# A change to a kernel

A Trainium2 kernel in Tile. Each change is traced through the code before it is run; then its result is given, and at the end why.

## The inputs

From the reference program:

~~~python
kernel_name = 'mk_seq_postln_d1_jaxref_r8_8416f4'
_drawn_inputs = setup_inputs
def setup_inputs(seed: int=0):
    np.random.seed(seed)
    _w = jnp.asarray
    def _L0_attn_setup():
        import jax, jax.numpy as jnp
        import numpy as np
        INFTY_APPROX = 1e+30
        ROTARY_BASE = 10000.0
        D_HEAD = 128
        def rope(x, base=ROTARY_BASE):
            *_, length, width = x.shape
            half = width // 2
            positions = jnp.arange(length)[:, None].astype(jnp.float32)
            ang_freqs = jnp.power(base, -jnp.arange(half) / half)[None, :]
            radians = positions * ang_freqs
            cos = jnp.cos(radians).astype(x.dtype)[None, None]
            sin = jnp.sin(radians).astype(x.dtype)[None, None]
            even, odd = jnp.split(x, 2, axis=-1)
            return jnp.concatenate([even * cos - odd * sin, even * sin + odd * cos], axis=-1)
        key = jax.random.key(seed)
        ks = jax.random.split(key, 5)
        B, T, M, H, D = (2, 256, 128, 8, D_HEAD)
        x = jax.random.normal(ks[0], (B, T, M), dtype=jnp.float32)
        scale = M ** (-0.5)
        wq = jax.random.normal(ks[1], (M, H, D), dtype=jnp.float32) * scale
        wk = jax.random.normal(ks[2], (M, H, D), dtype=jnp.float32) * scale
        wv = jax.random.normal(ks[3], (M, H, D), dtype=jnp.float32) * scale
        wo = jax.random.normal(ks[4], (H, D, M), dtype=jnp.float32) * scale
        return {'x': x, 'wq': wq, 'wk': wk, 'wv': wv, 'wo': wo}
    _L0_attn_in = _L0_attn_setup()
    def _L0_ffn_setup():
        import jax, jax.numpy as jnp
        import numpy as np
        EPS = 1e-12
        def rms_norm(t, gamma):
            n = jnp.maximum(jnp.linalg.norm(t, axis=-1, keepdims=True), EPS)
            scale = jnp.sqrt(jnp.asarray(t.shape[-1], t.dtype))
            return t / n * scale * gamma
        key = jax.random.key(seed)
        ks = jax.random.split(key, 4)
        b, s, d = (4, 512, 128)
        e, t = (8, 64)
        hidden = 4 * d
        return {'x': jax.random.normal(ks[0], (b, s, d), dtype=jnp.float32), 'gamma_x': jnp.ones((d,), dtype=jnp.float32), 'gamma_slot': jnp.ones((d,), dtype=jnp.float32), 'slot_embeds': jax.random.normal(ks[1], (e, t, d), dtype=jnp.float32), 'w1': jax.random.normal(ks[2], (d, hidden), dtype=jnp.float32) * (1.0 / np.sqrt(d)), 'w2': jax.random.normal(ks[3], (hidden, d), dtype=jnp.float32) * (1.0 / np.sqrt(hidden))}
    _L0_ffn_in = _L0_ffn_setup()
    _d = {'L0_attn_x': _L0_attn_in['x'], 'L0_attn_wq': _L0_attn_in['wq'], 'L0_attn_wk': _L0_attn_in['wk'], 'L0_attn_wv': _L0_attn_in['wv'], 'L0_attn_wo': _L0_attn_in['wo'], 'L0_ffn_gamma_x': _L0_ffn_in['gamma_x'], 'L0_ffn_gamma_slot': _L0_ffn_in['gamma_slot'], 'L0_ffn_slot_embeds': _L0_ffn_in['slot_embeds'], 'L0_ffn_w1': _L0_ffn_in['w1'], 'L0_ffn_w2': _L0_ffn_in['w2']}
    _x0 = _d['L0_attn_x']
    _d['L0_attn_x'] = jax.random.normal(jax.random.fold_in(jax.random.key(seed), 1), (8, 1024, 128), dtype=_x0.dtype)
    del _x0
    return _d
def setup_inputs(seed=0):
    import zlib
    import numpy as np
    out = dict(_drawn_inputs(seed))
    spreads = {'L0_ffn_gamma_x': (1.0, 0.2), 'L0_ffn_gamma_slot': (1.0, 0.2)}
    factors = {}
    for name, (base, spread) in spreads.items():
        noise = np.random.default_rng([zlib.crc32(name.encode()), seed]).standard_normal(out[name].shape)
        drawn = base * np.exp(spread * noise) if base else spread * noise
        out[name] = jnp.asarray(drawn.astype(out[name].dtype))
    for name, factor in factors.items():
        out[name] = (out[name] * factor).astype(out[name].dtype)
    return out
~~~

## The kernel

This version passes the check below. Lines that stand in the diff are not repeated here, as marked.

~~~python
from contextlib import ExitStack
import numpy as np
import concourse.bass as bass
import concourse.tile as tile
from concourse import mybir
from concourse._compat import with_exitstack
F32 = mybir.dt.float32
F32R = mybir.dt.float32r
BF16 = mybir.dt.bfloat16
AF = mybir.ActivationFunctionType
ALU = mybir.AluOpType
AX = mybir.AxisListType
B, T, M, H = 8, 1024, 128, 8
NB = T // 128
E, ET = 8, 64
HID = 512
@with_exitstack
def attn_ffn_kernel(ctx, tc, x, wq, wk, wv, wo, gamma_x, gamma_slot, slot_embeds, w1, w2,
                    cosd, sind, identd, maskd, out):
    nc = tc.nc
# ... lines 21 to 27 stand in the diff
    def mm(o, a, b, start, stop=False):
        PE.matmul(o, a, b, start=start, stop=stop, skip_group_check=True)
    def mm3(o, a, b, start, stop):
# ... lines 31 to 38 stand in the diff
        S.copy(hi, src)
        V.tensor_tensor(lo, src, f(hi), ALU.subtract)
    def split_p(src, hi, lo):
        S.copy(hi, src)
        G.tensor_tensor(lo, src, f(hi), ALU.subtract)
    ident = const([128, 128], F32, "ident")
    nc.sync.dma_start(ident, identd)
    identb = const([128, 128], BF16, "identb")
    maskb = const([128, 128], BF16, "maskb")
    V.tensor_copy(identb, ident)
    cos2 = const([128, T], F32, "cos2")
    sin2 = const([128, T], F32, "sin2")
    w1h, w1l = const([128, HID], F32R, "w1h"), const([128, HID], F32R, "w1l")
    w2h, w2l = const([128, 4, 128], F32R, "w2h"), const([128, 4, 128], F32R, "w2l")
    seh, sel = const([128, E * ET], F32R, "seh"), const([128, E * ET], F32R, "sel")
    wqk = [(const([128, H * 128], F32R, n + "h"), const([128, H * 128], F32R, n + "l")) for n in ("wq", "wk")]
    Wh, Wl = const([128, H * 128], F32R, "Wh"), const([128, H * 128], F32R, "Wl")
    mhalf = const([128, NB], F32, "mhalf")
# ... lines 57 to 66 stand in the diff
        return t
    xT = {}
    x0 = load_x(0)
    for i, (wsrc, scale) in enumerate(((wq, 1.0 / 128.0), (wk, None))):
        t = wp.tile([128, 2, T], F32, name=f"wload{i}", tag="rot" if i == 0 else "t2")
        t = t[:, 0, :]
        nc.sync.dma_start(t, wsrc.rearrange("m h d -> m (h d)"))
        if scale is not None:
            V.tensor_scalar(t, t, scale, None, ALU.mult)
        split_v(t, wqk[i][0], wqk[i][1])
    nc.sync.dma_start(cos2, cosd)
# ... lines 78 to 84 stand in the diff
        wot = wt[:, 2:4, :].rearrange("p a (b c) -> p (a b) c", c=128)
        wvT = fbuf("wvT")[:, 0:2, :].rearrange("p a c -> p (a c)")
        nc.scalar.dma_start(wvt, wv.rearrange("m h d -> m (h d)"))
        nc.scalar.dma_start(wot, wo.rearrange("h d m -> d h m"))
        for g in range(2):
            p = misc()
            for i in range(4):
                h = 4 * g + i
                PE.transpose(p[:, i * 128:(i + 1) * 128], wvt[:, h * 128:(h + 1) * 128], ident)
            V.tensor_copy(wvT[:, g * 512:(g + 1) * 512], p)
        for g in range(2):
            p = misc()
            for i in range(4):
                h = 4 * g + i
                mm(p[:, i * 128:(i + 1) * 128], wvT[:, h * 128:(h + 1) * 128], wot[:, h, :], i == 0, i == 3)
            split_v(p, Wh[:, g * 512:(g + 1) * 512], Wl[:, g * 512:(g + 1) * 512])
    def setup_ffn():
        fb = fbuf("fset")
        t = fb[:, 0, :]
        nc.sync.dma_start(t, w1)
        split_p(t, w1h, w1l)
        t = fb[:, 1, :].rearrange("p (n c) -> p n c", n=4)
        nc.sync.dma_start(t, w2.rearrange("(n p) d -> p n d", p=128))
        split_p(t, w2h, w2l)
        nc.sync.dma_start(gx, gamma_x.rearrange("(d o) -> d o", o=1))
        nc.sync.dma_start(gs, gamma_slot.rearrange("(d o) -> d o", o=1))
# ... lines 111 to 117 stand in the diff
        G.tensor_tensor(ss[:, 0:4], ss[:, 0:4], mhalf[:, 0:4], ALU.pow)
        for i in range(4):
            V.tensor_scalar(sq[:, i, :], se[:, i, :], ss[:, i:i + 1], None, ALU.mult)
# ... lines 121 to 127 stand in the diff
        split_p(s2, seh, sel)
# ... lines 129 to 148 stand in the diff
        hl = []
        def pe(g, st):
            if not hl:
                hl.append(wp.tile([128, T], F32R, name=f"xTh{b}", tag="xTh", bufs=1))
                hl.append(wp.tile([128, T], F32R, name=f"xTl{b}", tag="xTl", bufs=1))
                xT[b] = hl
            st.append(misc())
            for i in range(4):
                PE.transpose(st[0][:, i * 128:(i + 1) * 128], src()[:, 4 * g + i, :], ident)
        for g in range(2):
            st = []
            cs = slice(g * 512, (g + 1) * 512)
            at(t + g, lambda g=g, st=st: pe(g, st))
            at(t + g + 0.8, lambda cs=cs, st=st: S.copy(hl[0][:, cs], st[0]))
            at(t + g + 1.6, lambda cs=cs, st=st: V.tensor_tensor(hl[1][:, cs], st[0], f(hl[0])[:, cs], ALU.subtract))
    def proj(t0, t1, t2_, t3, b, h):
        hs = slice(h * 128, (h + 1) * 128)
        rt = []
        def pe(i, g, st):
            wh, wl = wqk[i]
            cs = slice(g * 512, (g + 1) * 512)
            st.append(misc())
            mm3(st[0], (wh[:, hs], wl[:, hs]), (xT[b][0][:, cs], xT[b][1][:, cs]), True, True)
        def rot(i, g, st):
            if not rt:
                rt.append(wp.tile([128, 2, T], F32, name=f"rot{b}_{h}", tag="rot", bufs=1))
                rt.append(wp.tile([128, 2, T], F32, name=f"t2{b}_{h}", tag="t2", bufs=1))
            cs = slice(g * 512, (g + 1) * 512)
            V.tensor_tensor(rt[0][:, i, cs], st[0], cos2[:, cs], ALU.mult)
            V.tensor_tensor(rt[1][:, i, cs], st[0], sin2[:, cs], ALU.mult)
        def dma():
            G.dma_start(rt[0][0:64], rt[1][64:128], accum_op=ALU.add)
            G.dma_start(rt[0][64:128], rt[1][0:64], accum_op=ALU.add)
        def shi(i, g):
            if (b, h) not in qk:
                qk[b, h] = (wp.tile([128, 2, T], F32R, name=f"qkh{b}_{h}", tag="qkh", bufs=2),
                            wp.tile([128, 2, T], F32R, name=f"qkl{b}_{h}", tag="qkl", bufs=2))
            cs = slice(g * 512, (g + 1) * 512)
            S.copy(qk[b, h][0][:, i, cs], rt[0][:, i, cs])
        def slo(i, g):
            hi, lo = qk[b, h]
            cs = slice(g * 512, (g + 1) * 512)
            G.tensor_tensor(lo[:, i, cs], rt[0][:, i, cs], f(hi)[:, i, cs], ALU.subtract)
        for n, (g, i) in enumerate(((0, 0), (0, 1), (1, 0), (1, 1))):
            st = []
            t = t0 + n * (t1 - t0) / 4
            at(t, lambda i=i, g=g, st=st: pe(i, g, st))
            at(t + 0.9, lambda i=i, g=g, st=st: rot(i, g, st))
            if n == 3:
                at(t + 2.4, dma)
            t = t2_ + n * (t3 - t2_) / 4
            at(t, lambda i=i, g=g: shi(i, g))
            at(t + 0.8, lambda i=i, g=g: slo(i, g))
    def uproj(t, b, h, g):
        cs = slice(h * 128, (h + 2) * 128)
        st = []
        def pe():
            st.append(misc())
            for i in range(2):
                js = slice((2 * g + i) * 128, (2 * g + i + 1) * 128)
                o = st[0][:, i * 256:(i + 1) * 256]
                mm(o, xT[b][0][:, js], Wh[:, cs], i == 0)
                mm(o, xT[b][0][:, js], Wl[:, cs], False)
                mm(o, xT[b][1][:, js], Wh[:, cs], False, True)
        def hi():
# ... lines 214 to 219 stand in the diff
        at(t, pe)
        at(t + 0.9, hi)
        at(t + 1.7, lo)
    def srows(t0, t1, b, h, c):
        k = 1 + c
        def row(i, t, dt):
            ib = 4 * c + i
            n = (ib + 1) * 128
            hn = n // k
            qs = slice(ib * 128, (ib + 1) * 128)
            w = max(hn, 256)
            p = []
            s = {}
            def pe(g):
                hi, lo = qk[b, h]
                p.append(misc())
                o = p[g][:, 0:w]
                ks = slice(g * hn, g * hn + w)
                mm(o, hi[:, 0, qs], hi[:, 1, ks], True)
                mm(o, hi[:, 0, qs], lo[:, 1, ks], False)
                mm(o, lo[:, 0, qs], hi[:, 1, ks], False, g < k - 1)
                if g == k - 1:
                    mm(p[g][:, hn - 128:hn], identb, maskb, False, True)
            def mx(g):
                if g == 0:
                    s["nm"] = wp.tile([128, 3], F32, name=f"nm{b}_{h}_{ib}", tag="nm", bufs=4)
                    s["l"] = wp.tile([128, 4], F32, name=f"l{b}_{h}_{ib}", tag="l", bufs=4)
                V.tensor_reduce(s["nm"][:, g:g + 1], p[g][:, 0:hn], AX.X, ALU.max, negate=True)
                if g == 1:
                    V.tensor_tensor(s["nm"][:, 2:3], s["nm"][:, 0:1], s["nm"][:, 1:2], ALU.min)
            def ex(g):
                if g == 0:
                    Pt[b, h, ib] = wp.tile([128, n], F32, name=f"P{b}_{h}_{ib}", tag=f"P{ib}", bufs=1)
                m = s["nm"][:, 2 * c:2 * c + 1]
                S.activation(Pt[b, h, ib][:, g * hn:(g + 1) * hn], p[g][:, 0:hn], AF.Exp, bias=m,
                             scale=1.0, accum_out=s["l"][:, g:g + 1])
            def rc():
                l = s["l"]
                if c:
                    V.tensor_tensor(l[:, 2:3], l[:, 0:1], l[:, 1:2], ALU.add)
                V.reciprocal(l[:, 3:4], l[:, 2 * c:2 * c + 1])
            def nrm():
                P = Pt[b, h, ib]
                G.tensor_scalar(P, P, s["l"][:, 3:4], 1.0, ALU.mult, ALU.mult)
            for g in range(k):
                at(t + g * dt / k, lambda g=g: pe(g))
                at(t + g * dt / k + 1.0, lambda g=g: mx(g))
            te = t + (k - 1) * dt / k + 1.9
            for g in range(k):
                at(te + 0.7 * g, lambda g=g: ex(g))
            te += 0.7 * k
            at(te + 0.4, rc)
            at(te + 0.8, nrm)
        wts = [max(2 * (4 * c + i + 1), 3) for i in range(4)]
        tot = float(sum(wts))
        t = t0
        for i in range(4):
# ... lines 277 to 290 stand in the diff
                c0 = 128 * i0
            s = {}
            def pe():
                s["p"] = misc()
                for slot, ib, j in blocks:
# ... lines 296 to 328 stand in the diff
            at(t + AVLAG, pm2)
# ... lines 330 to 571 stand in the diff
    prep_x(-30, 0, lambda: xs[0])
    proj(-28.0, -20.0, -16.0, -8.0, 0, 0)
    at(-20.0, setup_W)
    at(-5.0, setup_ffn)
    seq = [(b, h) for b in range(B) for h in range(H)]
    for n, (b, h) in enumerate(seq):
        t = n * TP
        if h == H - 3 and b + 1 < B:
            at(t, lambda b=b: xload(b + 1))
        if h == H - 2 and b + 1 < B:
            prep_x(t + 0.70 * TP, b + 1, lambda b=b: xs[b + 1])
        if n + 1 < len(seq):
            proj(t, t + 0.58 * TP, t + 0.64 * TP, t + 0.96 * TP, *seq[n + 1])
        if h % 2 == 0:
            for g, o in enumerate((0.27, 0.42, 0.55, 0.62)):
                uproj(t + o * TP, b, h, g)
        srows(t, t + 0.48 * TP, b, h, 0)
        srows(t + 0.5 * TP, t + 0.98 * TP, b, h, 1)
# ... lines 590 to 596 stand in the diff
        'L0_ffn_gamma_slot', 'L0_ffn_slot_embeds', 'L0_ffn_w1', 'L0_ffn_w2']
def _consts():
    f = np.arange(64, dtype=np.float32)
    freq = np.power(np.float32(10000.0), -f / np.float32(64)).astype(np.float32)
    rad = np.arange(T, dtype=np.float32)[None, :] * freq[:, None]
    c, s = np.cos(rad).astype(np.float32), np.sin(rad).astype(np.float32)
    cos2 = np.concatenate([c, c], 0)
    sin2 = np.concatenate([s, -s], 0)
    ident = np.eye(128, dtype=np.float32)
    i = np.arange(128)
    mask = np.where(i[None, :] > i[:, None], np.float32(-1e30), np.float32(0)).astype(mybir.dt.np(BF16))
    return {"cos2": cos2, "sin2": sin2, "identity": ident, "mask": mask}
def kernel(**inputs):
    import concourse.bacc as _bacc
    from concourse.bass_utils import run_bass_kernel_spmd as _run
    nc = _bacc.Bacc("TRN2", target_bir_lowering=False, num_devices=1)
    arrays, args = {}, []
    for name in _INS:
        a = np.ascontiguousarray(inputs[name])
        arrays[f"in_{name}"] = a
        args.append(nc.dram_tensor(f"in_{name}", a.shape, mybir.dt.from_np(a.dtype), kind="ExternalInput").ap())
    for name, a in _consts().items():
        a = np.ascontiguousarray(a)
        arrays[f"c_{name}"] = a
        args.append(nc.dram_tensor(f"c_{name}", a.shape, mybir.dt.from_np(a.dtype), kind="ExternalInput").ap())
    args.append(nc.dram_tensor("out_0", (B, T, M), F32, kind="ExternalOutput").ap())
    with tile.TileContext(nc, schedule_with_timeline_sim=True) as tc:
        attn_ffn_kernel(tc, *args)
    r = _run(nc, [arrays], core_ids=[0])
    return r.results[0]["out_0"]
~~~

## The check

Each version is built for the chip and then run in the instruction-level simulator with its race detector on. The run must end, and the outputs must be finite and agree with the reference within bounds. A version can fail by a data race, a semaphore race, a deadlock, NaN or inf, wrong values, a read of memory that it has not written, or a refusal by the build. The simulator fills memory that was never written with NaN and refuses most reads of bytes that still belong to an earlier tile. Tile gives a tile its slot at its first write; tiles of one tag take their slots in the order in which the code first writes them, while other ready work may be reordered; a deadlock over slots is found when the kernel is built.

## Change 1, to the kernel above

~~~diff
--- before.py
+++ after.py
@@ -21,7 +21,7 @@
     V, S, G, PE = nc.vector, nc.scalar, nc.gpsimd, nc.tensor
     cp = ctx.enter_context(tc.tile_pool(name="cp", bufs=1))
     wp = ctx.enter_context(tc.tile_pool(name="wp", bufs=1))
-    pm = ctx.enter_context(tc.tile_pool(name="pm", bufs=5, space=bass.MemoryType.PSUM))
+    pm = ctx.enter_context(tc.tile_pool(name="pm", bufs=6, space=bass.MemoryType.PSUM))
     ps = ctx.enter_context(tc.tile_pool(name="ps", bufs=1, space=bass.MemoryType.PSUM))
     def const(shape, dt, name):
         return cp.tile(shape, dt, name=name, tag=name)
@@ -31,8 +31,8 @@
         mm(o, a[0], b[0], start)
         mm(o, a[0], b[1], False)
         mm(o, a[1], b[0], False, stop)
-    def misc(dt=F32, name="pm"):
-        return pm.tile([128, 512], dt, name=name, tag="pm")
+    def misc(name="pm"):
+        return pm.tile([128, 512], F32, name=name, tag="pm")
     def f(t):
         return t.bitcast(F32)
     def split_v(src, hi, lo):
@@ -57,10 +57,8 @@
     G.memset(mhalf, -0.5)
     gx = const([128, 1], F32, "gx")
     gs = const([128, 1], F32, "gs")
-    t2h = [const([128, 512], F32R, f"t2h{i}") for i in range(2)]
-    t2l = [const([128, 512], F32R, f"t2l{i}") for i in range(2)]
-    for t in t2h + t2l:
-        V.memset(f(t)[:, 0:128], 0.0)
+    ones = const([128, 128], F32, "ones")
+    V.memset(ones, 1.0)
     def load_x(b):
         t = wp.tile([128, NB, 128], F32, name=f"x{b}", tag="x", bufs=1)
         nc.sync.dma_start(t, x[b].rearrange("(n p) d -> p n d", p=128))
@@ -78,7 +76,7 @@
     nc.sync.dma_start(sin2, sind)
     nc.sync.dma_start(maskb, maskd)
     def fbuf(name):
-        return wp.tile([128, 4, 512], F32, name=name, tag="fb", bufs=2)
+        return wp.tile([128, 4, 512], F32, name=name, tag="Ls", bufs=2)
     def setup_W():
         wt = fbuf("wt")
         wvt = wt[:, 0:2, :].rearrange("p a c -> p (a c)")
@@ -111,7 +109,7 @@
         se = fb[:, 2, :].rearrange("p (n c) -> p n c", n=4)
         nc.sync.dma_start(se, slot_embeds.rearrange("e t d -> (e t) d").rearrange("(n p) d -> p n d", p=128))
         sq = fb[:, 3, :].rearrange("p (n c) -> p n c", n=4)
-        ss = wp.tile([128, NB], F32, name="ss", tag="rs", bufs=2)
+        ss = wp.tile([128, NB], F32, name="ss", tag="ssw", bufs=1)
         V.tensor_tensor(sq, se, se, ALU.mult)
         V.tensor_reduce(ss[:, 0:4], sq, AX.X, ALU.add)
         V.tensor_scalar(ss[:, 0:4], ss[:, 0:4], 1e-24, 1.0 / 128.0, ALU.max, ALU.mult)
@@ -121,7 +119,7 @@
         p = misc()
         for i in range(4):
             PE.transpose(p[:, i * 128:(i + 1) * 128], sq[:, i, :], ident)
-        gg = wp.tile([128, 1], F32, name="gg", tag="nM", bufs=4)
+        gg = wp.tile([128, 1], F32, name="gg", tag="ssw2", bufs=1)
         V.tensor_tensor(gg, gx, gs, ALU.mult)
         s2 = fb[:, 2, :]
         V.tensor_scalar(s2, p, gg, None, ALU.mult)
@@ -129,20 +127,9 @@
     plan = []
     def at(t, fn):
         plan.append((t, len(plan), fn))
-    def combine(l, nm, n, key):
-        m = wp.tile([128, n], F32, name=f"cm{key}", tag="cm", bufs=2)
-        V.tensor_reduce(m, nm, AX.X, ALU.min)
-        e = wp.tile([128, n, 2], F32, name=f"ce{key}", tag="ce", bufs=2)
-        V.tensor_tensor(e, m[:, :, None].to_broadcast([128, n, 2]), nm, ALU.subtract)
-        S.activation(e, e, AF.Exp)
-        V.tensor_tensor(l, l, e, ALU.mult)
-        r = wp.tile([128, n], F32, name=f"cr{key}", tag="cr", bufs=2)
-        V.tensor_reduce(r, l, AX.X, ALU.add)
-        V.reciprocal(r, r)
-        V.tensor_tensor(e, e, r[:, :, None].to_broadcast([128, n, 2]), ALU.mult)
-        return e
     qk = {}
     u = {}
+    uf = {}
     Pt = {}
     Ot = {}
     def prep_x(t, b, src):
@@ -214,6 +201,9 @@
             u[b, h, g] = (wp.tile([128, 2, 256], F32R, name=f"uh{b}_{h}_{g}", tag=f"uh{g}", bufs=1),
                           wp.tile([128, 2, 256], F32R, name=f"ul{b}_{h}_{g}", tag=f"ul{g}", bufs=1))
             S.copy(u[b, h, g][0], st[0].rearrange("p (a c) -> p a c", a=2))
+            if g % 2:
+                uf[b, h, g] = wp.tile([128, 256], F32, name=f"uf{b}_{h}_{g}", tag=f"uf{g}", bufs=1)
+                S.copy(uf[b, h, g], st[0][:, 256:512])
         def lo():
             uh, ul = u[b, h, g]
             V.tensor_tensor(ul, st[0].rearrange("p (a c) -> p a c", a=2), f(uh), ALU.subtract)
@@ -277,14 +267,13 @@
             dt = (t1 - t0) * wts[i] / tot
             row(i, t, dt)
             t += dt
-    ctr = [0]
     def av(t0, t1, b, h, c):
         last = h == H - 1
         def group(jb, t):
             t2 = jb == 4 * c + 2
             if t2:
                 blocks = [(1, 4 * c + 3, jb + 1), (2, jb, jb), (3, 4 * c + 3, jb)]
-                c0 = 128
+                c0 = 256
             else:
                 i0 = max(0, jb - 4 * c)
                 blocks = [(i, 4 * c + i, jb) for i in range(i0, 4)]
@@ -296,33 +285,27 @@
                     PE.transpose(s["p"][:, slot * 128:(slot + 1) * 128], Pt[b, h, ib][:, j * 128:(j + 1) * 128],
                                  ident)
             def hi():
+                s["h"] = wp.tile([128, 512], F32R, name=f"Th{b}_{h}_{jb}", tag="Th", bufs=TB)
+                s["l"] = wp.tile([128, 512], F32R, name=f"Tl{b}_{h}_{jb}", tag="Tl", bufs=TB)
+                S.copy(s["h"][:, c0:512], s["p"][:, c0:512])
                 if t2:
-                    i = ctr[0] % 2
-                    ctr[0] += 1
-                    s["h"], s["l"] = t2h[i], t2l[i]
-                else:
-                    s["h"] = wp.tile([128, 512], F32R, name=f"Th{b}_{h}_{jb}", tag="Th", bufs=3)
-                    s["l"] = wp.tile([128, 512], F32R, name=f"Tl{b}_{h}_{jb}", tag="Tl", bufs=3)
-                S.copy(s["h"][:, c0:512], s["p"][:, c0:512])
+                    s["f"] = wp.tile([128, 128], F32, name=f"Tf{b}_{h}_{jb}", tag="Tf", bufs=2)
+                    S.copy(s["f"], s["p"][:, 128:256])
             def lo():
                 V.tensor_tensor(s["l"][:, c0:512], s["p"][:, c0:512], f(s["h"])[:, c0:512], ALU.subtract)
-            def acc(j, o0, s0, n, stop):
-                uh, ul = u[b, h - h % 2, j // 2]
-                us = slice((h % 2) * 128, (h % 2) * 128 + 128)
-                uh, ul = uh[:, j % 2, us], ul[:, j % 2, us]
-                o = Ot[b, c][:, o0:o0 + n]
-                ph, pl = s["h"], s["l"]
-                mm(o, uh, ph[:, s0:s0 + n], h == 0 and j == 0)
-                mm(o, ul, ph[:, s0:s0 + n], False)
-                mm(o, uh, pl[:, s0:s0 + n], False, stop)
             def pm2():
                 if (b, c) not in Ot:
                     Ot[b, c] = ps.tile([128, 512], F32, name=f"O{b}_{c}", tag=f"O{c}", bufs=1)
+                uh, ul = u[b, h - h % 2, jb // 2]
+                us = slice((h % 2) * 128, (h % 2) * 128 + 128)
+                uh, ul = uh[:, jb % 2, us], ul[:, jb % 2, us]
+                o = Ot[b, c][:, c0:512]
+                ph, pl = s["h"][:, c0:512], s["l"][:, c0:512]
+                mm(o, uh, ph, h == 0 and jb == 0)
+                mm(o, ul, ph, False)
+                mm(o, uh, pl, False)
                 if t2:
-                    acc(jb, 256, 256, 256, False)
-                    acc(jb + 1, 256, 0, 256, last)
-                else:
-                    acc(jb, c0, c0, 512 - c0, False)
+                    mm(Ot[b, c][:, 384:512], uf[b, h - h % 2, (jb + 1) // 2][:, us], s["f"], False, last)
             at(t, pe)
             at(t + 0.8, hi)
             at(t + 1.6, lo)
@@ -330,242 +313,267 @@
         n = 4 * c + 3
         for jb in range(n):
             group(jb, t0 + (t1 - t0) * jb / n)
-    def layernorm_stats(t, y, r):
-        def stats(i):
-            if i == 0:
-                r["st"] = wp.tile([128, NB, 6], F32, name="st", tag="st", bufs=2)
-                r["mv"] = wp.tile([128, NB, 2], F32, name="mv", tag="mv", bufs=2)
-            V.bn_stats(r["st"][:, i, :], y()[:, i, :])
-            V.bn_aggr(r["mv"][:, i, :], r["st"][:, i, :])
-        def add():
-            r["rs"] = wp.tile([128, NB], F32, name="rs", tag="rs", bufs=2)
-            V.tensor_scalar(r["rs"], r["mv"][:, :, 1], 1e-5, None, ALU.add)
-        for i in range(NB):
-            at(t + 0.6 * i, lambda i=i: stats(i))
-        t += 0.6 * NB
-        at(t + 0.4, add)
-        at(t + 0.8, lambda: G.tensor_tensor(r["rs"], r["rs"], mhalf, ALU.pow))
-        return t + 2.0
-    def add_T(t, src, c, res, dst):
-        st = []
-        def pe():
-            st.append(misc())
-            for i in range(4):
-                PE.transpose(st[0][:, i * 128:(i + 1) * 128], src()[:, i * 128:(i + 1) * 128], ident)
-        at(t, pe)
-        at(t + 0.9, lambda: V.tensor_tensor(dst()[:, 4 * c:4 * c + 4, :],
-                                            st[0].rearrange("p (a c) -> p a c", a=4),
-                                            res()[:, 4 * c:4 * c + 4, :], ALU.add))
-    def ffn(b, tO0, tO1, dt):
+    def ffn(b, tO, dt, alt=False, tmid=None):
         r = {}
-        def y():
-            return r["y"]
+        def tl(key, shape, dtype, tag, bufs=1, atag=None, abufs=1):
+            if alt and atag:
+                tag, bufs = atag, abufs
+            r[key] = wp.tile(shape, dtype, name=f"f{b}_{key}", tag=tag, bufs=bufs)
+            return r[key]
         def evac(c):
             if c == 0:
                 r["xr"] = load_x(b)
-                r["y"] = wp.tile([128, NB, 128], F32, name=f"y{b}", tag="y", bufs=1)
-            r["os"] = wp.tile([128, 512], F32, name=f"os{b}_{c}", tag="os", bufs=1)
-            S.copy(r["os"], Ot[b, c])
-        for c, t in ((0, tO0), (1, tO1)):
-            at(t, lambda c=c: evac(c))
-            add_T(t + 0.9, lambda: r["os"], c, lambda: r["xr"], y)
-        t = layernorm_stats(tO1 + 2.5, y, r)
-        def fz0():
-            r["fz"] = fz = wp.tile([128, NB], F32, name=f"fz{b}", tag="fz", bufs=2)
-            V.tensor_tensor(fz, r["rs"], r["rs"], ALU.mult)
-            V.tensor_tensor(fz, fz, r["mv"][:, :, 1], ALU.mult)
+                tl("y", [128, NB, 128], F32, "y", 1, "rot", 1)
+            tl(f"os{c}", [128, 512], F32, "os", OSB)
+            S.copy(r[f"os{c}"], Ot[b, c])
+        def tpe(key, src):
+            r[key] = misc()
+            for i in range(4):
+                PE.transpose(r[key][:, i * 128:(i + 1) * 128], r[src][:, i * 128:(i + 1) * 128], ident)
+        def tadd(key, c, res):
+            cs = slice(4 * c, 4 * c + 4)
+            V.tensor_tensor(r["y"][:, cs, :], r[key].rearrange("p (a c) -> p a c", a=4), r[res][:, cs, :], ALU.add)
+        def stats(c, i):
+            if i == 0:
+                tl(f"st{c}", [128, 4, 6], F32, "st", 2)
+                tl(f"mv{c}", [128, 4, 2], F32, "mv", 4)
+            V.bn_stats(r[f"st{c}"][:, i, :], r["y"][:, 4 * c + i, :])
+            V.bn_aggr(r[f"mv{c}"][:, i, :], r[f"st{c}"][:, i, :])
+        def addeps(c):
+            tl(f"rs{c}", [128, 4], F32, "rs", 4)
+            V.tensor_scalar(r[f"rs{c}"], r[f"mv{c}"][:, :, 1], 1e-5, None, ALU.add)
+        def rstd(c):
+            G.tensor_tensor(r[f"rs{c}"], r[f"rs{c}"], mhalf[:, 0:4], ALU.pow)
+        def apply(c, i):
+            yi = r["y"][:, 4 * c + i, :]
+            V.tensor_scalar(yi, yi, r[f"mv{c}"][:, i, 0:1], r[f"rs{c}"][:, i:i + 1], ALU.subtract, ALU.mult)
+        def norm_t(t, c):
+            for i in range(4):
+                at(t + 0.6 * i, lambda i=i: stats(c, i))
+            at(t + 2.6, lambda: addeps(c))
+            at(t + 3.0, lambda: rstd(c))
+            return t + 4.4
+        def fz0(c):
+            fz = tl(f"fz{c}", [128, 4], F32, "fz", 4)
+            V.tensor_tensor(fz, r[f"rs{c}"], r[f"rs{c}"], ALU.mult)
+            V.tensor_tensor(fz, fz, r[f"mv{c}"][:, :, 1], ALU.mult)
             V.tensor_scalar(fz, fz, 1e-24 / 128.0, None, ALU.max)
-        def x1(i):
-            V.tensor_scalar(r["y"][:, i, :], r["y"][:, i, :], r["mv"][:, i, 0:1], r["rs"][:, i:i + 1],
-                            ALU.subtract, ALU.mult)
-        at(t, fz0)
-        at(t + 0.6, lambda: G.tensor_tensor(r["fz"], r["fz"], mhalf, ALU.pow))
-        for i in range(NB):
-            at(t + 0.7 + 0.3 * i, lambda i=i: x1(i))
-        t += 3.5
+        def fz1(c):
+            G.tensor_tensor(r[f"fz{c}"], r[f"fz{c}"], mhalf[:, 0:4], ALU.pow)
         def zv(c):
             if c == 0:
-                for n in ("zh", "zl"):
-                    r[n] = wp.tile([128, NB, 128], F32R, name=f"{n}{b}", tag=n, bufs=1)
-                for n in ("zTh", "zTl"):
-                    r[n] = wp.tile([128, T], F32R, name=f"{n}{b}", tag=n, bufs=1)
-            r["z", c] = wp.tile([128, 4, 128], F32, name=f"z{b}_{c}", tag="os", bufs=1)
+                tl("zh", [128, NB, 128], F32R, "zh", 1, "t2", 1)
+                tl("zl", [128, NB, 128], F32R, "zl", 1, "xTh", 1)
+            tl(f"z{c}", [128, 4, 128], F32, "os", OSB)
             for j in range(4):
-                i = 4 * c + j
-                V.tensor_scalar(r["z", c][:, j, :], r["y"][:, i, :], r["fz"][:, i:i + 1], None, ALU.mult)
+                V.tensor_scalar(r[f"z{c}"][:, j, :], r["y"][:, 4 * c + j, :], r[f"fz{c}"][:, j:j + 1], None, ALU.mult)
         def zpe(c):
-            r["zp", c] = misc()
+            r[f"zp{c}"] = misc()
             for j in range(4):
-                PE.transpose(r["zp", c][:, j * 128:(j + 1) * 128], r["z", c][:, j, :], ident)
+                PE.transpose(r[f"zp{c}"][:, j * 128:(j + 1) * 128], r[f"z{c}"][:, j, :], ident)
+        def hi(key, src, tag="f"):
+            tl("h" + key, [128, 512], F32R, tag + "h", 2 if tag == "f" else TB, "Th", TB)
+            tl("l" + key, [128, 512], F32R, tag + "l", 2 if tag == "f" else TB, "Tl", TB)
+            S.copy(r["h" + key], src)
+        def lo(key, src, eng):
+            eng.tensor_tensor(r["l" + key], src, f(r["h" + key]), ALU.subtract)
+        def pair(key):
+            return r["h" + key], r["l" + key]
         def zhi(c):
-            S.copy(r["zh"][:, 4 * c:4 * c + 4, :], r["z", c])
-            S.copy(r["zTh"][:, c * 512:(c + 1) * 512], r["zp", c])
+            S.copy(r["zh"][:, 4 * c:4 * c + 4, :], r[f"z{c}"])
+            hi(f"z{c}", r[f"zp{c}"])
         def zlo(c):
-            sl, cs = slice(4 * c, 4 * c + 4), slice(c * 512, (c + 1) * 512)
-            G.tensor_tensor(r["zl"][:, sl, :], r["z", c], f(r["zh"])[:, sl, :], ALU.subtract)
-            V.tensor_tensor(r["zTl"][:, cs], r["zp", c], f(r["zTh"])[:, cs], ALU.subtract)
+            sl = slice(4 * c, 4 * c + 4)
+            G.tensor_tensor(r["zl"][:, sl, :], r[f"z{c}"], f(r["zh"])[:, sl, :], ALU.subtract)
+            lo(f"z{c}", r[f"zp{c}"], V)
+        def lpe(i):
+            r[f"L{i}"] = misc()
+            zh, zl = pair(f"z{i // 4}")
+            ss = slice((i % 4) * 128, (i % 4 + 1) * 128)
+            mm3(r[f"L{i}"], (zh[:, ss], zl[:, ss]), (seh, sel), True, True)
+        def lcp(i):
+            if i % 4 == 0:
+                tl(f"Ls{i // 4}", [128, 4, 512], F32, "Ls", 2, "qkh", 2)
+            S.copy(r[f"Ls{i // 4}"][:, i % 4, :], r[f"L{i}"])
+        def Ls(i):
+            return r[f"Ls{i // 4}"][:, i % 4, :]
+        def lmx(i):
+            if i == 0:
+                tl("nM", [128, NB, 3], F32, "nM", 2)
+            V.tensor_reduce(r["nM"][:, i, 0:1], r[f"L{i}"], AX.X, ALU.max, negate=True)
+            if i == 1:
+                tl("R", [128, 512], F32, "R", 1, "xTl", 1)
+                V.tensor_tensor(r["R"], r["L1"], Ls(0), ALU.max)
+            elif i:
+                V.tensor_tensor(r["R"], r[f"L{i}"], r["R"], ALU.max)
         for c in range(2):
+            t = tO[c]
+            at(t, lambda c=c: evac(c))
+            at(t + 0.9, lambda c=c: tpe(f"ot{c}", f"os{c}"))
+            at(t + 1.8, lambda c=c: tadd(f"ot{c}", c, "xr"))
+            t = norm_t(t + 2.6, c)
+            at(t, lambda c=c: fz0(c))
+            at(t + 0.5, lambda c=c: fz1(c))
+            for i in range(4):
+                at(t + 0.6 + 0.25 * i, lambda c=c, i=i: apply(c, i))
+            t += 2.4
+            if c == 1 and tmid is not None:
+                t = max(t, tmid)
             at(t, lambda c=c: zv(c))
             at(t + 1.0, lambda c=c: zpe(c))
             at(t + 1.8, lambda c=c: zhi(c))
-            at(t + 3.0, lambda c=c: zlo(c))
-            t += 4.5
-        def lpe(n, c):
-            ns, cs = slice(n * 128, (n + 1) * 128), slice(c * 512, (c + 1) * 512)
-            r["L", c] = misc()
-            mm3(r["L", c], (seh[:, ns], sel[:, ns]), (r["zTh"][:, cs], r["zTl"][:, cs]), True, True)
-        def lmx(n, c):
-            if (n, c) == (0, 0):
-                r["ld"] = wp.tile([128, 4, 2], F32, name=f"ld{b}", tag="ld", bufs=2)
-                r["nd"] = wp.tile([128, 4, 2], F32, name=f"nd{b}", tag="nd", bufs=2)
-            V.tensor_reduce(r["nd"][:, n, c:c + 1], r["L", c], AX.X, ALU.max, negate=True)
-        def lex(n, c):
-            if n % 2 == 0 and c == 0:
-                r["D", n // 2] = fbuf(f"D{b}_{n}")
-            S.activation(r["D", n // 2][:, 2 * (n % 2) + c, :], r["L", c], AF.Exp, bias=r["nd"][:, n, c:c + 1],
-                         scale=1.0, accum_out=r["ld"][:, n, c:c + 1])
-        def lnorm(n):
-            for c in range(2):
-                d = r["D", n // 2][:, 2 * (n % 2) + c, :]
-                G.tensor_scalar(d, d, r["ef"][:, n, c:c + 1], 1.0, ALU.mult, ALU.mult)
-        for n in range(4):
-            for c in range(2):
-                at(t, lambda n=n, c=c: lpe(n, c))
-                at(t + 1.1, lambda n=n, c=c: lmx(n, c))
-                at(t + 2.0, lambda n=n, c=c: lex(n, c))
+            at(t + 2.8, lambda c=c: zlo(c))
+            t += 4.4
+            for i in range(4 * c, 4 * c + 4):
+                at(t, lambda i=i: lpe(i))
+                at(t + 1.0, lambda i=i: lcp(i))
+                at(t + 1.7, lambda i=i: lmx(i))
                 t += dt
-        t += 3.0
-        def comb():
-            r["ef"] = combine(r["ld"], r["nd"], 4, f"f{b}")
-        at(t, comb)
-        t += 2.5
-        for n in range(4):
-            at(t + 0.9 * n, lambda n=n: lnorm(n))
-        t += 4.5
-        def dpe(i):
-            r["dp", i] = misc()
-            for n in range(4):
-                d = r["D", n // 2][:, 2 * (n % 2) + i // 4, (i % 4) * 128:(i % 4 + 1) * 128]
-                PE.transpose(r["dp", i][:, n * 128:(n + 1) * 128], d, ident)
-        def hi(key, src, tag="f"):
-            r["h", key] = wp.tile([128, 512], F32R, name=f"h{b}_{key}", tag=tag + "h", bufs=2 if tag == "f" else 3)
-            r["l", key] = wp.tile([128, 512], F32R, name=f"l{b}_{key}", tag=tag + "l", bufs=2 if tag == "f" else 3)
-            S.copy(r["h", key], src)
-        def lo(key, src, eng):
-            eng.tensor_tensor(r["l", key], src, f(r["h", key]), ALU.subtract)
+        t += 2.0
+        def rmax():
+            tl("mc", [128, 4], F32, "mc", 2)
+            V.tensor_reduce(r["mc"], r["rt"].rearrange("p (a c) -> p a c", a=4), AX.X, ALU.max)
+        def bcpe(col):
+            r["mb"] = misc()
+            for k in range(4):
+                mm(r["mb"][:, k * 128:(k + 1) * 128], r[col][:, k:k + 1].to_broadcast([128, 128]), ident,
+                   k == 0, k == 3)
+        def bccp():
+            tl("MB", [128, 512], F32, "MB", 1, "xTl", 1)
+            S.copy(r["MB"], r["mb"])
+        at(t, lambda: tpe("rt", "R"))
+        at(t + 0.9, rmax)
+        at(t + 1.8, lambda: bcpe("mc"))
+        at(t + 3.0, bccp)
+        t += 3.8
+        def D(i):
+            return r["ft"][:, i % 4, :]
+        def dsub(i):
+            if i == 0:
+                tl("ft", [128, 4, 512], F32, "ft", 1, "qkl", 2)
+            V.tensor_tensor(D(i), Ls(i), r["MB"], ALU.subtract)
+        def dex(i):
+            S.activation(D(i), D(i), AF.Exp)
+        def dsum(i):
+            if i == 1:
+                G.tensor_tensor(r["R"], D(0), D(1), ALU.add)
+            elif i:
+                G.tensor_tensor(r["R"], r["R"], D(i), ALU.add)
         def spe(i):
             if i == 0:
-                r["acc"] = pm.tile([128, 512], F32, name=f"slp{b}", tag="acc", bufs=1)
-            mm3(r["acc"], (r["zh"][:, i, :], r["zl"][:, i, :]), (r["h", f"d{i}"], r["l", f"d{i}"]), i == 0, i == NB - 1)
+                r["acc"] = misc(name="slp")
+            mm3(r["acc"], (r["zh"][:, i, :], r["zl"][:, i, :]), pair(f"d{i}"), i == 0, i == NB - 1)
         for i in range(NB):
-            at(t, lambda i=i: dpe(i))
-            at(t + 0.9, lambda i=i: hi(f"d{i}", r["dp", i]))
-            at(t + 1.8, lambda i=i: lo(f"d{i}", r["dp", i], V))
-            at(t + 3.2, lambda i=i: spe(i))
+            at(t, lambda i=i: dsub(i))
+            at(t + 0.8, lambda i=i: dex(i))
+            at(t + 1.6, lambda i=i: hi(f"d{i}", D(i)))
+            at(t + 2.4, lambda i=i: lo(f"d{i}", D(i), G))
+            at(t + 3.8, lambda i=i: dsum(i))
+            at(t + 4.4, lambda i=i: spe(i))
             t += dt
-        t += 3.0
-        def sl():
-            r["sh"] = wp.tile([128, 512], F32R, name=f"slh{b}", tag="fh", bufs=2)
-            r["sl"] = wp.tile([128, 512], F32R, name=f"sll{b}", tag="fl", bufs=2)
-            S.activation(r["sh"], r["acc"], AF.Copy, scale=gx)
-        at(t, sl)
-        at(t + 0.9, lambda: V.scalar_tensor_tensor(r["sl"], r["acc"], gx, f(r["sh"]), ALU.mult, ALU.subtract))
-        t += 2.2
+        t += 4.5
+        def cspe():
+            r["cs"] = misc()
+            for k in range(4):
+                mm(r["cs"][:, k:k + 1], r["R"][:, k * 128:(k + 1) * 128], ones[:, 0:1], k == 0, k == 3)
+        def crcp():
+            tl("rc", [128, 4], F32, "mc", 2)
+            V.reciprocal(r["rc"], r["cs"][:, 0:4])
+        def scs():
+            tl("sl", [128, 512], F32, "os", OSB)
+            V.scalar_tensor_tensor(r["sl"], r["acc"], gx, r["MB"], ALU.mult, ALU.mult)
+        at(t, cspe)
+        at(t + 0.7, crcp)
+        at(t + 1.2, lambda: bcpe("rc"))
+        at(t + 2.4, bccp)
+        at(t + 3.2, scs)
+        at(t + 4.1, lambda: hi("s", r["sl"]))
+        at(t + 5.0, lambda: lo("s", r["sl"], V))
+        t += 6.2
         def hpe(k):
             ks = slice(k * 128, (k + 1) * 128)
-            r["hp", k] = misc()
-            mm3(r["hp", k], (w1h[:, ks], w1l[:, ks]), (r["sh"], r["sl"]), True, True)
+            r[f"hp{k}"] = misc()
+            mm3(r[f"hp{k}"], (w1h[:, ks], w1l[:, ks]), pair("s"), True, True)
         def hcp(k):
             if k == 0:
-                r["hs"] = fbuf(f"hp{b}")
-            S.copy(r["hs"][:, k, :], r["hp", k])
+                tl("hid", [128, 4, 512], F32, "ft", 1, "qkl", 2)
+            S.copy(r["hid"][:, k, :], r[f"hp{k}"])
         for k in range(4):
             at(t, lambda k=k: hpe(k))
             at(t + 1.1, lambda k=k: hcp(k))
             t += dt
         t += 1.5
-        at(t, lambda: S.activation(r["hs"], r["hs"], AF.Gelu))
-        t += 5.5
+        at(t, lambda: S.activation(r["hid"], r["hid"], AF.Gelu))
+        t += 5.0
         def ppe(k):
             if k == 0:
-                r["acc"] = pm.tile([128, 512], F32, name=f"pp{b}", tag="acc", bufs=1)
-            mm3(r["acc"], (w2h[:, k, :], w2l[:, k, :]), (r["h", f"g{k}"], r["l", f"g{k}"]), k == 0, k == 3)
+                r["acc"] = misc(name="pp")
+            mm3(r["acc"], (w2h[:, k, :], w2l[:, k, :]), pair(f"g{k}"), k == 0, k == 3)
         for k in range(4):
-            at(t, lambda k=k: hi(f"g{k}", r["hs"][:, k, :]))
-            at(t + 0.9, lambda k=k: lo(f"g{k}", r["hs"][:, k, :], G))
+            at(t, lambda k=k: hi(f"g{k}", r["hid"][:, k, :]))
+            at(t + 0.9, lambda k=k: lo(f"g{k}", r["hid"][:, k, :], G))
             at(t + 2.8, lambda k=k: ppe(k))
             t += dt
         t += 2.5
         def pcp():
-            r["pt"] = wp.tile([128, 512], F32, name=f"pt{b}", tag="os", bufs=1)
+            tl("pt", [128, 512], F32, "os", OSB)
             S.copy(r["pt"], r["acc"])
-        def ptr():
-            r["pp"] = misc()
-            for k in range(4):
-                PE.transpose(r["pp"][:, k * 128:(k + 1) * 128], r["pt"][:, k * 128:(k + 1) * 128], ident)
         at(t, pcp)
-        at(t + 0.9, ptr)
+        at(t + 0.9, lambda: tpe("pp", "pt"))
         at(t + 1.8, lambda: hi("pr", r["pp"]))
         at(t + 2.7, lambda: lo("pr", r["pp"], V))
         t += 1.0
-        def cpe(i):
-            r["C"] = misc()
-            r["C", i] = r["C"]
-            ss = slice(i * 128, (i + 1) * 128)
-            mm3(r["C", i], (r["zTh"][:, ss], r["zTl"][:, ss]), (seh, sel), True, True)
-        def cmx(i):
-            r["nM", i] = wp.tile([128, 3], F32, name=f"nN{b}_{i}", tag="nM", bufs=4)
-            V.tensor_reduce(r["nM", i][:, 0:1], r["C", i], AX.X, ALU.max, negate=True)
         def cex(i):
-            if i % 4 == 0:
-                r["Ec", i // 4] = fbuf(f"Ec{b}_{i}")
-            S.activation(r["Ec", i // 4][:, i % 4, :], r["C", i], AF.Exp, bias=r["nM", i][:, 0:1], scale=1.0,
-                         accum_out=r["nM", i][:, 1:2])
+            S.activation(Ls(i), Ls(i), AF.Exp, bias=r["nM"][:, i, 0:1], scale=1.0, accum_out=r["nM"][:, i, 1:2])
         def crc(i):
-            V.reciprocal(r["nM", i][:, 2:3], r["nM", i][:, 1:2])
+            V.reciprocal(r["nM"][:, i, 2:3], r["nM"][:, i, 1:2])
         def cnr(i):
-            e = r["Ec", i // 4][:, i % 4, :]
-            G.tensor_scalar(e, e, r["nM", i][:, 2:3], 1.0, ALU.mult, ALU.mult)
+            G.tensor_scalar(Ls(i), Ls(i), r["nM"][:, i, 2:3], 1.0, ALU.mult, ALU.mult)
         def etr(c, n):
-            r["ep", n] = misc()
-            for i in range(4):
-                PE.transpose(r["ep", n][:, i * 128:(i + 1) * 128], r["Ec", c][:, i, n * 128:(n + 1) * 128], ident)
+            r[f"ep{n}"] = misc()
+            for i in range(4):
+                PE.transpose(r[f"ep{n}"][:, i * 128:(i + 1) * 128], Ls(4 * c + i)[:, n * 128:(n + 1) * 128], ident)
         def epe(c, n):
             if n == 0:
-                r["acc"] = pm.tile([128, 512], F32, name=f"po{b}_{c}", tag="acc", bufs=1)
+                r["acc"] = misc(name="po")
             ns = slice(n * 128, (n + 1) * 128)
-            mm3(r["acc"], (r["h", "pr"][:, ns], r["l", "pr"][:, ns]), (r["h", f"e{n}"], r["l", f"e{n}"]),
-                n == 0, n == 3)
-        def ocp():
-            r["os"] = wp.tile([128, 512], F32, name=f"of{b}", tag="os", bufs=1)
-            S.copy(r["os"], r["acc"])
+            ph, pl = pair("pr")
+            mm3(r["acc"], (ph[:, ns], pl[:, ns]), pair(f"e{n}"), n == 0, n == 3)
+        def ocp(c):
+            tl(f"of{c}", [128, 512], F32, "os", OSB)
+            S.copy(r[f"of{c}"], r["acc"])
+        def store(c):
+            cs = slice(4 * c, 4 * c + 4)
+            nc.sync.dma_start(out[b].rearrange("(n p) d -> p n d", p=128)[:, cs, :], r["y"][:, cs, :])
         for c in range(2):
             for j in range(4):
                 i = 4 * c + j
-                at(t, lambda i=i: cpe(i))
-                at(t + 1.1, lambda i=i: cmx(i))
-                at(t + 2.0, lambda i=i: cex(i))
-                at(t + 3.0, lambda i=i: crc(i))
-                at(t + 3.4, lambda i=i: cnr(i))
-                t += dt
-            te = t + 2.5
+                at(t, lambda i=i: cex(i))
+                at(t + 1.0, lambda i=i: crc(i))
+                at(t + 1.4, lambda i=i: cnr(i))
+                t += 0.6 * dt
+            te = t + 2.0
             for n in range(4):
                 at(te, lambda c=c, n=n: etr(c, n))
-                at(te + 0.9, lambda n=n: hi(f"e{n}", r["ep", n], "T"))
-                at(te + 1.8, lambda n=n: lo(f"e{n}", r["ep", n], V))
+                at(te + 0.9, lambda n=n: hi(f"e{n}", r[f"ep{n}"], "T"))
+                at(te + 1.8, lambda n=n: lo(f"e{n}", r[f"ep{n}"], V))
                 at(te + 3.2, lambda c=c, n=n: epe(c, n))
                 te += dt
             te += 3.0
-            at(te, ocp)
-            add_T(te + 0.9, lambda: r["os"], c, y, y)
-        t = layernorm_stats(te + 2.5, y, r)
-        for i in range(NB):
-            at(t + 0.3 * i, lambda i=i: x1(i))
-        at(t + 2.4, lambda: nc.sync.dma_start(out[b].rearrange("(n p) d -> p n d", p=128), r["y"]))
-        return t + 3.0
+            at(te, lambda c=c: ocp(c))
+            at(te + 0.9, lambda c=c: tpe(f"ot{c}", f"of{c}"))
+            at(te + 1.8, lambda c=c: tadd(f"ot{c}", c, "y"))
+            tn = norm_t(te + 2.6, c)
+            for i in range(4):
+                at(tn + 0.25 * i, lambda c=c, i=i: apply(c, i))
+            at(tn + 1.6, lambda c=c: store(c))
+            t = max(t, te - 2 * dt)
+        return tn
     TP = 27.0
     AVLAG = 3.2
-    FDT = 2.6
+    FDT = 3.2
+    TB = 3
+    OSB = 2
     xs = {0: x0}
     def xload(b):
         xs[b] = load_x(b)
@@ -590,7 +598,8 @@
         av(t + 0.62 * TP, t + 0.96 * TP, b, h, 0)
         av(t + 1.08 * TP, t + 1.56 * TP, b, h, 1)
         if h == H - 1:
-            ffn(b, t + 1.10 * TP, t + 1.58 * TP + 4.0, FDT if b + 1 < B else 1.6)
+            ffn(b, (t + 1.02 * TP, t + 1.58 * TP + 4.0), FDT if b + 1 < B else 1.6, b + 1 == B,
+                (len(seq) - 1.5) * TP if False else None)
     for _, _, fn in sorted(plan, key=lambda o: o[:2]):
         fn()
 _INS = ['L0_attn_x', 'L0_attn_wq', 'L0_attn_wk', 'L0_attn_wv', 'L0_attn_wo', 'L0_ffn_gamma_x',
~~~

### Trace

1. The hunks in order.
 - Pool `pm` goes from 5 to 6 banks. `misc` is F32 only.
 - `t2h`/`t2l` are removed and the constant `ones` is added.
 - `fbuf` moves from tag `fb` to tag `Ls`, bufs 2. `ss` and `gg` move to `ssw` and `ssw2`.
 - `combine` is removed. `uf` (tags `uf1`, `uf3`) is added in `uproj`.
 - `av`: the `t2` group takes `c0 = 256`, a new tile `Tf` and one plain F32 matmul.
 - `ffn` is rewritten. `tl(...)` picks the tag, and with `alt` it picks `atag`. New tiles include `R`, `MB`, `ft` and `mc`. Accumulators come from `misc`.
 - Constants: `FDT = 3.2`, `TB = 3`, `OSB = 2`. The call passes `b + 1 == B` as `alt`.

2. PSUM count. Before: 5 `pm`, 1 `acc`, `O0` and `O1`, 8 banks. After: 6 `pm` and 2 `ps`, 8 banks. The new `ffn` text has no tile with tag `acc`; `slp`, `pp` and `po` all use `misc(name=...)`. The Trainium skill's PSUM page gives 8 banks per partition, so this closes.

3. SBUF space, in bytes per partition, with small tiles padded to 32.
 - Constants: ident 512, identb 256, maskb 256, cos2/sin2 8192, w1 4096, w2 4096, se 4096, wqk 16384, W 8192, three small ones 96, `ones` 512. Sum 46688.
 - Working tiles: x 4096, rot 8192, t2 8192, qkh/qkl 32768, xTh/xTl 8192, uh/ul 16384, uf 2048, P 18432, Th/Tl 12288, Tf 1024, y 4096, os 4096, zh/zl 8192, fh/fl 8192, Ls 16384, R/MB 4096, ft 8192. Sum 164864.
 - Small: ssw 32, ssw2 32, nm 128, l 128, st 192, mv 128, rs 128, fz 128, nM 192, mc 64. Sum 1152.
 - Total 212704. The SBUF page of the Trainium skill leaves about 208 KiB, that is 212992. It fits narrowly, with little certainty to spare because that limit is stated as approximate.

4. The `av` change. For c=0, jb=2 the blocks are (1, P3, j=3), (2, P2, j=2), (3, P3, j=2). Slots 2 and 3 are columns 256:512 and use u for j=2, which matches `c0 = 256`. Slot 1 goes to `Tf` and accumulates into columns 384:512 with `uf[b, h - h % 2, (jb + 1) // 2]`, key 3//2 = 1. `uf` is written when `g % 2`, from `st[0][:, 256:512]`, which is i=1, j=2g+1=3. For c=1, jb=6 the key is 3 and j=7. Names and contents agree. Only h=0, jb=0 starts the bank, as before.

5. Does a single-slot `uf` or `uh` tag close a cycle? `uf3` is last read for an odd head at about (1.08+0.411)TP+3.2 = 1.61TP. The next `uf3` is written at 1.62TP+0.9 = 1.653TP. The reader comes first in the code. `uf1` is read only for c=0, which is earlier. No cycle here.

6. Setup. `wt`, `wvT` and `fset` take tag `Ls` with 2 slots. The third waits for the first, whose last reader (the `Wh` matmuls) comes earlier in the plan. `ones` is written by `V.memset(ones, 1.0)` before use.

7. New operands. `bcpe` multiplies a broadcast `[128,128]` F32 column by `ident`: out[m,n] = mc[n], the wanted row broadcast. `cspe` uses `R` chunks against `ones[:, 0:1]`, giving sums per slot. `lmx` has one PSUM input per VectorE instruction (`r["L1"]` with `Ls(0)`, later `L{i}` with `R`). GpSimd's `dsum`, `lo(..., G)` and `cnr` operate on SBUF only. All legal in kind.

8. Long-lived `pm` tiles. `slp` is held from `spe(0)` to `scs`. Slots come from a free pool, so the other tiles rotate in 5, the number they had before. `mb` and `cs` are each short. No cycle follows from the printed times, though the exact peak is not summed.

9. `ffn` for b = 0..6 (`alt` False). `R` has its own tag, with `MB` separate. `MB` is written by `bccp` and read by `dsub(0..7)`. The second `MB` waits for those reads, and its source `rc` depends on nothing from the second `MB`. `os` with 2 slots serves os0, z0, os1, z1, sl, pt, of0, of1, each released before two later ones. `mc` with 2 slots holds mc, then rc. `y` ends about 205 units after the head's start, before the next `evac(0)` at 216+27.5.

10. `ffn` for b = 7 (`alt` True). `y` goes to `rot`, `zh` to `t2`, `zl` to `xTh`, `Ls` to `qkh`, `ft` to `qkl`. The last `proj` and `srows` uses of those tags come earlier. `Th` with 3 slots: d tiles live 2.8 units at spacing 1.6, two at a time. The e tiles live 2.3, also two, plus `pr` makes three. That holds.

11. Tag `xTl` in the same call. The lines are `tl("R", [128, 512], F32, "R", 1, "xTl", 1)` and `tl("MB", [128, 512], F32, "MB", 1, "xTl", 1)`. With `if alt and atag: tag, bufs = atag, abufs` both land on tag `xTl`, bufs=1, the tag `prep_x` also opens with `bufs=1`. So `R` and `MB` compete for one slot. Is `R` dead when `MB` is first written?

12. Accesses by plan order for b=7: `lmx(1)` first writes `R`; `lmx(2..7)` update it; `tpe("rt", "R")` reads it; `bccp` first writes `MB` with `S.copy(r["MB"], r["mb"])`. Later `dsum(1)` executes `G.tensor_tensor(r["R"], D(0), D(1), ALU.add)`, `dsum(2..7)` read and write `R`, and `cspe` reads `R`. `r["R"]` is not reassigned between, so these are accesses of the same tile object. Its release depends on all its accessors, the last being `cspe`.

13. The cycle. The first `MB` write needs the `xTl` slot, hence the release of `R`. That release needs `dsum(1)`. `dsum(1)` reads `D(0)` and `D(1)`, written by `dsub`: `V.tensor_tensor(D(i), Ls(i), r["MB"], ALU.subtract)`, which needs `MB` written. Reordering cannot break it, since every edge is a data or slot dependency. A second slot does not exist, because every user of `xTl` asks for `bufs=1`. The scheduler has no ready instruction that leads out.

14. The rest of the b=7 tail. The second `MB` would meet the same slot, after the stuck point. `store(c)` covers both halves of `out[b]`. Nothing there fails earlier.

15. Ranking. The `R`/`MB` cycle on `xTl` in the last batch is certain on every schedule and is met while slots are assigned, before simulation. The only rival is the tight space total of step 3, which by the sum fits. The forecast is a deadlock found at the build.

Verdict before the run: it deadlocks (chance of passing: 3 in 100).

### Result

The version deadlocked.

~~~text
DeadlockException: Deadlock detected!
Tile f7_MB_24008 (needed by I-24009, InstTensorCopy from kernel.py::443) is waiting for a slot of tag 'xTl' of pool 'wp' (bufs=1); all of that tag's slots are held by f7_R_23909.
If the tiles on a line above must be live at the same time, raise bufs= for their tag or give some of them another tag.
  line 632, in kernel: with tile.TileContext(nc, schedule_with_timeline_sim=True) as tc:
~~~

## Trying a fix

Steps 11 to 13 found this fault: `f7_MB_24008` waits for the one `xTl` slot, which `f7_R_23909` holds. The repair here lets both tiles live together; tag `MB`, already reserved for batches 0 to 6, supplies a slot without more SBUF.

~~~diff
--- before.py
+++ after.py
@@ -440,5 +440,5 @@
                    k == 0, k == 3)
         def bccp():
-            tl("MB", [128, 512], F32, "MB", 1, "xTl", 1)
+            tl("MB", [128, 512], F32, "MB", 1)
             S.copy(r["MB"], r["mb"])
         at(t, lambda: tpe("rt", "R"))
~~~

Batch 7 now keeps `R` on `xTl` and puts `MB` on its own tag, so `dsub` can run while `R` lives. The second `MB` waits only for the eight `dsub` reads of the first, and batch 6 has finished with the tag by then. The space total of 212704 bytes is unchanged. What remains is a fault later in the batch 7 tail, or a value or race error that the build stop hid; the printed lifetimes and operands show none. Chance of passing: 90 in 100.

The patched version passed the check.

The run confirms that separating `MB` from `R` ends the deadlock, and it showed none of the later faults that the forecast left open; the patched version was not run on a chip. The patch cures the fault and keeps the rest of the change. It gives up only the borrowed place of `MB` in the last batch, where its own tag already had a slot. By the printed code, giving `R` its own tag in the last batch and leaving `MB` on `xTl` would part the two as well; that was not run.

## Why change 1 failed

The rule that decides the case is that a slot is held until all of a tile's accesses are done. The message names the tile that waits and the tile that holds the slot, and the code gives the accesses. `dsum` writes running sums into the same tile object, so `R` outlives `rmax`. Before the change there was no `R` or `MB`, and `prep_x` was the printed user of `xTl`. For b = 0 to 6 the tags `R` and `MB` keep the two apart.

On a chip. The build stops while the instructions are being ordered, so no program exists and nothing reaches a chip.

The trace in hindsight. The forecast was right, and steps 11 to 13 decided it. Recounts agree on the figures that matter: the space total is 46688 + 164864 + 1152 = 212704 bytes, narrowly below about 208 KiB. In step 9 the last store of a non-final batch falls about 204 units after the head's start, well before 243.5.

Step 8 left the peak of `pm` unsummed, and step 3 called its limit approximate. The patched version keeps the six banks, the same pool sizes and the same planned times, so its pass settles the space total and the `pm` rotation for the check, along with the `Th`, `qkh` and `rot` sharing of step 10. The trace named no second fault, and none showed.

To carry over. When tiles are moved onto shared tags, find for each tag the tiles that must be released before a later one gets a slot, and check that none of their accesses, including later in-place reuse such as a running sum, needs anything from the later tile.
